# A change to a kernel

A Trainium2 kernel in raw Bass. Each change is traced through the code before it is run; then its result is given, and at the end why.

## The inputs

From the reference program:

~~~python
kernel_name = 'mk_hybrid_d2_jaxref_r8_579c6a'
~~~

The reference program's inputs, by name, type and shape:

~~~text
L0_attn_a_u: float32 [4, 1024, 128]
L0_attn_a_A_log: float32 [16]
L0_attn_a_x_proj_w: float32 [96, 128]
L0_attn_a_dt_proj_w: float32 [128, 64]
L0_attn_a_dt_proj_b: float32 [128]
L0_attn_a_D: float32 [128]
L0_attn_b_g1: float32 [128]
L0_attn_b_Wq: float32 [1024, 128]
L0_attn_b_Wkv: float32 [128, 128]
L0_attn_b_Wout: float32 [128, 1024]
L0_attn_b_g2: float32 [128]
L0_ffn_kernel: float32 [128, 128]
L0_ffn_bias: float32 [128]
L0_ffn_a: float32 [128, 16]
L0_ffn_b: float32 [16, 128]
L1_attn_a_Qw: float32 [128, 128]
L1_attn_a_Kw: float32 [128, 128]
L1_attn_a_Vw: float32 [128, 128]
L1_attn_b_Wqkv: float32 [384, 128]
L1_attn_b_bqkv: float32 [384]
L1_attn_b_Wo: float32 [128, 128]
L1_attn_b_bo: float32 [128]
L1_attn_b_wq: float32 [8]
L1_attn_b_wk: float32 [8]
L1_ffn_ln1_weight: float32 [128]
L1_ffn_ln1_bias: float32 [128]
L1_ffn_ln2_weight: float32 [128]
L1_ffn_ln2_bias: float32 [128]
L1_ffn_qkv_weight: float32 [256, 128]
L1_ffn_proj_weight: float32 [128, 128]
L1_ffn_router_weight: float32 [128, 8]
L1_ffn_moe_w1: float32 [8, 128, 512]
L1_ffn_moe_w2: float32 [8, 512, 128]
~~~

## The kernel

This version passes the check below. Parts that the changes do not touch are left out, as marked.

~~~python
from contextlib import ExitStack
import numpy as np
import concourse.bass as bass
from concourse import mybir
F32 = mybir.dt.float32
BF16 = mybir.dt.bfloat16
F16 = mybir.dt.float16
I32 = mybir.dt.int32
U32 = mybir.dt.uint32
ALU = mybir.AluOpType
ACT = mybir.ActivationFunctionType
AX = mybir.AxisListType
RMAX = bass.bass_isa.ReduceOp.max
P = 128
D = 128
BATCH, SEQ = 4, 1024
TOKENS = BATCH * SEQ
TILES = TOKENS // P
BTILES = SEQ // P
GT = 4
# ... lines 21 to 23 left out
    def __init__(self, eng, sem, base=0):
        self.eng, self.sem, self.base, self.n = eng, sem, base, 0
# ... lines 26 to 39 left out
        step(eng.scalar_tensor_tensor(out=t, in0=y, scalar=-0.5, in1=y, op0=ALU.mult, op1=ALU.mult))
        step(eng.tensor_tensor(t, t, v, ALU.mult))
        step(eng.scalar_tensor_tensor(out=y, in0=t, scalar=1.5, in1=y, op0=ALU.add, op1=ALU.mult))
class Core:
# ... lines 44 to 46 left out
        self.ident = self.sb("ident", [P, P])
# ... lines 48 to 54 left out
    def sb(self, name, shape, dt=F32, ctx=None):
        return (ctx or self.ctx).enter_context(self.nc.sbuf_tensor(name, shape, dt))
    def ps(self, name, shape, dt=F32, ctx=None):
        return (ctx or self.ctx).enter_context(self.nc.psum_tensor(name, shape, dt))
    def sem(self, name):
        self.sems.append(self.nc.alloc_semaphore(name=name))
# ... lines 61 to 67 left out
    loaded, made = core.sem("x_loaded"), core.sem("ident_made")
# ... lines 69 to 93 left out
    step(dve.scalar_tensor_tensor(out=t, in0=t, scalar=n / 4.0, in1=t, op0=ALU.mult, op1=ALU.mult))
# ... lines 95 to 105 left out
def stream_stats(core, name, src=None, twice=False):
# ... lines 107 to 126 left out
def normalise(dve, core, out, g, last_inc=None):
    for j in range(GT):
        k = bass.ds(g * GT + j, 1)
        ins = dve.tensor_scalar(out[:, j, :], core.X[:, k, :], core.rstd[:, k], core.shift[:, k], ALU.mult, ALU.add)
    return ins
def ffn(core, name, w, bias, a_t, b):
    nc = core.nc
    with ExitStack() as ctx:
        sb = lambda n, s, dt=F32: core.sb(f"{name}_{n}", s, dt, ctx)
        ps = lambda n, s: core.ps(f"{name}_{n}", s, F32, ctx)
        sem = lambda n: core.sem(f"{name}_{n}")
        W, aT, B = sb("W", [D, D]), sb("aT", [16, D]), sb("B", [16, D])
        bias4, ones = sb("bias4", [1, GT, D]), sb("ones", [1, P])
# ... lines 140 to 142 left out
        nrm, uT = sb("nrm", [P, 2, GT, D]), sb("uT", [P, 2, GT * P])
        pT, pY = ps("pT", [P, 2, GT * P]), ps("pY", [P, 2, GT * P])
        pW = ps("pW", [P, D])
        loaded, chain, absmax, allmax, ones_made, ab_made, weff_made = map(
            sem, ("loaded", "chain", "absmax", "allmax", "ones_made", "ab_made", "weff_made"))
        normed, turned, copied, product, added = map(sem, ("normed", "turned", "copied", "product", "added"))
        flat = core.X[:].rearrange("p t d -> p (t d)")
        with nc.Block() as block:
# ... lines 151 to 158 left out
            def _(pool):
                pool.memset(ones[:], 1.0).then_inc(ones_made, 1)
# ... lines 161 to 163 left out
            def _(dve):
# ... lines 165 to 177 left out
                def norm(g, u):
                    dve.wait_ge(turned, g + 1)
                    normalise(dve, core, nrm[:, u], g).then_inc(normed, 1)
                norm(0, 0)
                def body(g, u, last):
# ... lines 183 to 186 left out
                    dve.tensor_tensor(flat[:, cols], flat[:, cols], pY[:, u, :], ALU.add).then_inc(added, 1)
                steps(dve, GROUPS, 2, 2, body)
            @block.tensor
            def _(pe):
                pe.sem_inc(turned, 2)
# ... lines 192 to 194 left out
                pe.wait_ge(ones_made, 1)
                pe.wait_ge(weff_made, 1)
                def turn(g, u):
                    pe.wait_ge(normed, g + 1)
# ... lines 199 to 201 left out
                    ins.then_inc(turned, 1)
# ... lines 203 to 215 left out
            def _(act):
                act.sem_inc(copied, 2)
                def body(g, u, last):
                    act.wait_ge(turned, g + 3)
                    act.wait_ge(product, g + 1)
                    act.activation(uT[:, u, :], pT[:, u, :], ACT.Copy).then_inc(copied, 1)
                steps(act, GROUPS, 2, 0, body)
def scan_block(core, name, wbc, wdt, dtw, dtb, a_log, dvec):
    nc = core.nc
    NS = 16
    with ExitStack() as ctx:
        sb = lambda n, s, dt=F32: core.sb(f"{name}_{n}", s, dt, ctx)
        ps = lambda n, s: core.ps(f"{name}_{n}", s, F32, ctx)
# ... lines 229 to 233 left out
        nrm = sb("nrm", [P, BTILES, D])
        uT, dtT, zc, zabs, zexp, zpos = (sb(n, [P, SEQ]) for n in ("uT", "dtT", "zc", "zabs", "zexp", "zpos"))
# ... lines 236 to 244 left out
        flat = core.X[:].rearrange("p t d -> p (t d)")
        H = SEQ // 2
        with nc.Block() as block:
            @block.sync
            def _(sp):
# ... lines 250 to 254 left out
                sp.dma_start(A[:], a_log.rearrange("(o n) -> o n", o=1).to_broadcast([P, NS])).then_inc(s["loaded"], 16)
# ... lines 256 to 272 left out
            def _(dve):
# ... lines 274 to 277 left out
                dve.tensor_scalar(diagD[:], core.ident[:], dcol[:, 0:1], None, ALU.mult).then_inc(s["diag_made"], 1)
                with dve.Fori(0, BATCH) as b:
# ... lines 280 to 284 left out
                    ins.then_inc(s["normed"], 1)
# ... lines 286 to 298 left out
                    dve.tensor_tensor(du[:], delta[:], uT[:], ALU.mult).then_inc(s["du_made"], 1)
# ... lines 300 to 312 left out
                    dve.tensor_tensor(flat[:, cols], flat[:, cols], pM[:], ALU.add).then_inc(s["added"], 1)
            @block.scalar
            def _(act):
# ... lines 316 to 318 left out
                act.activation(A[:], A[:], ACT.Copy, scale=-1.0).then_inc(s["a_made"], 1)
                act.wait_ge(s["a_made"], 2)
                act.sem_inc(s["b_copied"], 1)
                with act.Fori(0, BATCH) as b:
                    step = Chain(act, s["act_chain"], b * 2)
                    act.wait_ge(s["turned"], b + 1)
                    act.activation(uT[:], pM[:], ACT.Copy).then_inc(s["u_copied"], 1)
                    act.wait_ge(s["bc_made"], b + 1)
                    act.activation(hi[:], pM[0:96, :], ACT.Copy).then_inc(s["hi_made"], 1)
                    act.wait_ge(s["dt_made"], b + 1)
                    act.activation(dtT[0:64, :], pM[0:64, :], ACT.Copy).then_inc(s["dt_copied"], 1)
# ... lines 330 to 336 left out
                    def body(n, u, last):
# ... lines 338 to 340 left out
                        act.activation(Bs[:, u, :], pB[:], ACT.Copy).then_inc(s["b_copied"], 1)
# ... lines 342 to 345 left out
                    act.activation(yT[:], pY[:], ACT.Copy).then_inc(s["y_copied"], 1)
            @block.tensor
            def _(pe):
# ... lines 349 to 353 left out
                with pe.Fori(0, BATCH) as b:
                    pe.wait_ge(s["normed"], b + 1)
# ... lines 356 to 358 left out
                    ins.then_inc(s["turned"], 1)
# ... lines 360 to 386 left out
                    def body(n, u, last):
# ... lines 388 to 391 left out
                        for h in halves:
                            ins = pe.matmul(pY[:, h], core.ident[:], yc[:, u, h], start=False, stop=last,
                                            skip_group_check=True)
                        ins.then_inc(s["summed"], 1)
                    steps(pe, NS, 2, 2, body)
                    pe.wait_ge(s["y_copied"], b + 1)
                    pe.wait_ge(s["log_made"], b + 1)
                    for k in range(BTILES):
                        ins = pe.transpose(pM[:, bass.ts(k, P)], yT[:, bass.ts(k, P)], core.ident[:])
                    ins.then_inc(s["y_turned"], 1)
def causal_mqa(core, name, g1, wq_t, wkv_t, wout_t, g2):
    nc = core.nc
    NH, DH = 16, 64
    NQ = BTILES
    HALVES = NQ * (NQ + 1)
    HB = NH // 2
    RING, LAG = 4, 3
# ... lines 409 to 415 stand in the diff
        sem = lambda n: core.sem(f"{name}_{n}")
        Wq, Wkv, Wout = sb("Wq", [D, NH * DH]), sb("Wkv", [D, 2 * DH]), sb("Wout", [P, 8, D])
        gcol, g2row = sb("gcol", [P, 1]), sb("g2row", [P, D])
# ... lines 419 to 425 stand in the diff
        qraw, qsq, qn = sb("qraw", [P, 2, NH, DH]), sb("qsq", [P, NH, DH]), sb("qn", [P, NH, DH])
# ... lines 427 to 440 stand in the diff
            out = []
            for n, (tile, row) in enumerate(tiles):
                out += [("Q", tile, row, 0), ("Q", tile, row, 1)]
                if n > 0:
                    out += [("T",) + tiles[n - 1] + (0,), ("T",) + tiles[n - 1] + (1,)]
# ... lines 446 to 451 stand in the diff
            if not last:
# ... lines 453 to 459 stand in the diff
                        slots.append([outs.pop(0)] if h < 2 * qt + 1 else outs)
                    elif prep and (prep[0][0] != "T" or now - done[prep[0][1:3]] >= 5 or now >= prep[0][1] * (prep[0][1] + 1) - 3):
                        key = prep.pop(0)
                        if key[0] == "Q":
                            done[key[1:3]] = now
                        slots.append([key])
# ... lines 466 to 483 stand in the diff
                sp.dma_start(Wkv[:], wkv_t).then_inc(s["loaded"], 16)
                sp.dma_start(Wq[:], wq_t).then_inc(s["loaded"], 16)
                sp.dma_start(gcol[:], g1.rearrange("(d o) -> d o", o=1)).then_inc(s["loaded"], 16)
                sp.dma_start(Wout[:], wout_t.rearrange("(j p) n -> p j n", p=P)).then_inc(s["loaded"], 16)
# ... lines 488 to 533 stand in the diff
                        ins = dve.tensor_scalar(nrm[:, k, :], core.X[:, t, :], core.rstd2[:, t], core.shift2[:, t],
                                                ALU.mult, ALU.add)
                    ins.then_inc(s["normed"], 1)
                def side(key, b, base, n, step):
                    kind, qt, ahead, c = key
# ... lines 539 to 549 stand in the diff
                            newton_rsqrt(dve, step, krs[:], kss[:], ktmp[:])
                            step(dve.tensor_scalar(krs[:], krs[:], UNIT, None, ALU.mult))
                            step(dve.tensor_tensor(ksq[:], kv[:, :, 0:DH],
                                                   krs[:].rearrange("p (t o) -> p t o", o=1).to_broadcast([P, BTILES, DH]),
                                                   ALU.mult))
                            dve.tensor_copy(k2[:, :, 0, 0, :], ksq[:])
                            step(dve.tensor_copy(k2[:, :, 1, 1, :], ksq[:]))
                            dve.tensor_tensor(k2[:, :, 0, 1, :], ksq[:], k2[:, :, 0, 0, :], ALU.subtract)
                            dve.tensor_tensor(k2[:, :, 1, 0, :], ksq[:], k2[:, :, 1, 1, :], ALU.subtract)\
# ... lines 559 to 568 stand in the diff
                            newton_rsqrt(dve, step, qrs[:], qss[:], qtmp[:])
                            step(dve.tensor_scalar(qrs[:], qrs[:], UNIT, None, ALU.mult))
                            if not (qt == 0 and isinstance(row, int) and row == 0):
                                dve.wait_ge(s["q_split"], 2 * (row * NQ + qt))
# ... lines 573 to 587 stand in the diff
                    side(key, 0, 0, n, step)
# ... lines 589 to 623 stand in the diff
                pe.sem_inc(s["pv_done"], RING)
# ... lines 625 to 656 stand in the diff
                    pe.wait_ge(s["exped"], row * HALVES + 2)
                    bank = pS[:, 0].rearrange("p a c -> p (a c)").bitcast(F16)
                    for v in range(2):
                        for k in range(BTILES):
                            ins = pe.transpose(bank[:, bass.ts(v * BTILES + k, P)], k2[:, k, v].rearrange("p c d -> p (c d)"),
                                               identh[:])
                    ins.then_inc(s["k_turned"], 1)
                for n, key in enumerate(first_uses):
                    if n == 6:
                        turn_keys(0)
                    side(key, 0, 0, n)
                def row(b, last):
                    def scores(qt, kt, half):
                        h = qt * (qt + 1) + 2 * kt + half
                        pe.wait_ge(s["exped"], b * HALVES + h + 1)
                        for v in range(2):
                            for c in range(2):
                                ins = pe.matmul(pS[:, half, c, :], kT[:, v, bass.ts(kt, P)],
                                                qT[:, qt, HB * half + 4 * c:HB * half + 4 * c + 4, :].rearrange("p h q -> p (h q)"),
                                                start=(v == 0), stop=(v == 1 and kt < qt))
                        if kt == qt:
                            for c in range(2):
                                ins = pe.matmul(pS[:, half, c, :], core.identb[:], below[:].rearrange("p a q -> p (a q)"),
                                                start=False, stop=True)
                        ins.then_inc(s["s_made"], 1)
# ... lines 682 to 695 stand in the diff
                    pe.wait_ge(s["k_copied"], b + 1)
# ... lines 697 to 703 stand in the diff
                                late.append((qt, kt, half))
                                if len(late) > LAG:
                                    values(*late.pop(0))
                                for key in slots[h]:
                                    side(key, b, base, n)
                                    n += 1
                                h += 1
                    for args in late:
                        values(*args)
                    if not last:
                        turn_keys(b + 1)
# ... lines 715 to 721 stand in the diff
        with nc.Block() as block:
            @block.vector
            def _(dve):
                with dve.Fori(0, GROUPS) as g:
                    for j in range(GT):
                        t = bass.ds(g * GT + j, 1)
                        ins = dve.tensor_scalar(kv[:, j, :], OUT[:, t, :], core.rstd[:, t], core.shift[:, t], ALU.mult, ALU.add)
                    step = Chain(dve, chain, g * 3)
                    step(ins)
                    step(dve.tensor_tensor(kv[:, GT:2 * GT, :], kv[:, 0:GT, :],
                                           g2row[:].rearrange("p (o d) -> p o d", o=1).to_broadcast([P, GT, D]), ALU.mult))
                    ts = bass.ds(g * GT, GT)
                    step(dve.tensor_tensor(core.X[:, ts, :], core.X[:, ts, :], kv[:, GT:2 * GT, :], ALU.add))
def causal_single(core, name, qw, kw, vw):
    nc = core.nc
    NQ = BTILES
    SCALE = float(D) ** -0.5
    with ExitStack() as ctx:
        sb = lambda n, s, dt=F32: core.sb(f"{name}_{n}", s, dt, ctx)
        ps = lambda n, s: core.ps(f"{name}_{n}", s, F32, ctx)
        sem = lambda n: core.sem(f"{name}_{n}")
        Wq, Wk, Wv = sb("Wq", [D, D]), sb("Wk", [D, D]), sb("Wv", [D, D])
        hide = sb("hide", [P, P])
        nrm, uT, qT, kT, V = (sb(n, [P, SEQ]) for n in ("nrm", "uT", "qT", "kT", "V"))
        probs, pT = sb("probs", [P, 2, SEQ]), sb("pT", [P, SEQ])
        top, ntop, rowsum, inv = (sb(n, [P, NQ]) for n in ("top", "ntop", "rowsum", "inv"))
        pS, pT_, pO = ps("pS", [P, 2, SEQ]), ps("pTp", [P, SEQ]), ps("pO", [P, 2, 512])
        names = ("loaded hide_made normed turned u_copied q_made q_copied k_made k_copied v_made v_copied "
                 "s_made maxed scaled exped t_made t_copied o_made inverted added").split()
        s = dict(zip(names, map(sem, names)))
        with nc.Block() as block:
            @block.sync
            def _(sp):
                for t, a in ((Wq, qw), (Wk, kw), (Wv, vw)):
                    sp.dma_start(t[:], a).then_inc(s["loaded"], 16)
            @block.gpsimd
            def _(pool):
                pool.memset(hide[:], 0.0).then_inc(s["hide_made"], 1)
                pool.wait_ge(s["hide_made"], 1)
                pool.affine_select(out=hide[:], in_=hide[:], compare_op=ALU.is_ge, fill=-1e30, base=0,
                                   pattern=[[-1, P]], channel_multiplier=1).then_inc(s["hide_made"], 1)
            @block.vector
            def _(dve):
                dve.sem_inc(s["t_copied"], 1)
                dve.sem_inc(s["added"], 2)
                with dve.Fori(0, BATCH) as b:
# ... lines 768 to 771 left out
                    ins.then_inc(s["normed"], 1)
                    dve.wait_ge(s["k_made"], b + 1)
                    dve.tensor_copy(kT[:], pS[:, 1, :]).then_inc(s["k_copied"], 1)
                    def biggest(qt):
                        it = b * NQ + qt
                        dve.wait_ge(s["s_made"], it + 1)
# ... lines 778 to 783 left out
                    for qt in range(NQ):
# ... lines 785 to 789 left out
                        dve.tensor_copy(pT[:, 0:P * (qt + 1)], pT_[:, 0:P * (qt + 1)]).then_inc(s["t_copied"], 1)
                        dve.wait_ge(s["exped"], it + 3)
                        dve.reciprocal(inv[:, qt:qt + 1], rowsum[:, qt:qt + 1]).then_inc(s["inverted"], 1)
# ... lines 793 to 798 left out
            def _(act):
                act.sem_inc(s["exped"], 2)
                with act.Fori(0, BATCH) as b:
                    act.wait_ge(s["turned"], b + 1)
                    act.activation(uT[:], pS[:, 0, :], ACT.Copy).then_inc(s["u_copied"], 1)
                    act.wait_ge(s["q_made"], b + 1)
                    act.activation(qT[:], pS[:, 0, :], ACT.Copy).then_inc(s["q_copied"], 1)
                    act.wait_ge(s["v_made"], b + 1)
                    act.activation(V[:], pT_[:], ACT.Copy).then_inc(s["v_copied"], 1)
                    for qt in range(NQ):
# ... lines 809 to 812 left out
                        act.activation(probs[:, qt % 2, 0:w], pS[:, qt % 2, 0:w], ACT.Exp, bias=ntop[:, qt:qt + 1],
                                       scale=SCALE, accum_out=rowsum[:, qt:qt + 1]).then_inc(s["exped"], 1)
            @block.tensor
            def _(pe):
# ... lines 817 to 820 left out
                with pe.Fori(0, BATCH) as b:
                    halves = (slice(0, 512), slice(512, SEQ))
                    pe.wait_ge(s["normed"], b + 1)
                    pe.wait_ge(s["exped"], b * NQ + 2)
                    for k in range(BTILES):
                        ins = pe.transpose(pS[:, 0, bass.ts(k, P)], nrm[:, bass.ts(k, P)], core.ident[:])
                    ins.then_inc(s["turned"], 1)
# ... lines 828 to 834 left out
                    pe.wait_ge(s["t_copied"], b * NQ + 1)
# ... lines 836 to 839 left out
                    pe.wait_ge(s["k_copied"], b + 1)
                    def scores(qt):
                        pe.wait_ge(s["exped"], b * NQ + qt + 1)
# ... lines 843 to 848 left out
                        pe.matmul(pS[:, qt % 2, w - P:w], core.ident[:], hide[:], start=False, stop=True,
                                  skip_group_check=True).then_inc(s["s_made"], 1)
                    scores(0)
                    for qt in range(NQ):
# ... lines 853 to 855 left out
                        pe.wait_ge(s["exped"], it + 3)
                        if qt == 0:
                            pe.wait_ge(s["v_copied"], b + 1)
# ... lines 859 to 868 left out
class Experts:
    NE, TOP, FFN = 8, 2, 512
    CAP = 1280
    ROWS = NE * CAP
    HD, NKV = 8, 8
# ... lines 874 to 876 left out
        self.core = core
# ... lines 878 to 901 left out
def experts(core, name, ex):
    nc = core.nc
    NE, CAP, HD, NKV, QW = ex.NE, ex.CAP, ex.HD, ex.NKV, ex.QW
    sem = lambda n: core.sem(f"{name}_{n}")
    with ExitStack() as top:
# ... lines 907 to 912 left out
        with ExitStack() as ctx:
# ... lines 914 to 918 left out
            with nc.Block() as block:
                @block.gpsimd
                def _(pool):
# ... lines 922 to 926 left out
                    pool.wait_ge(scattered, 16 * 2 * TILES)
        expert_products(core, name, ex)
        with ExitStack() as ctx:
            G = core.sb(f"{name}_G", [P, 2, TILES, D], F32, ctx)
# ... lines 931 to 954 left out
def row_attention(core, name, ex, HA):
    nc = core.nc
    HD, NKV, QW = ex.HD, ex.NKV, ex.QW
    with ExitStack() as ctx:
        sb = lambda n, s, dt=F32: core.sb(f"{name}_{n}", s, dt, ctx)
        ps = lambda n, s: core.ps(f"{name}_{n}", s, F32, ctx)
# ... lines 961 to 966 left out
        loaded, widened, bias_made, bias_kept, folded = map(sem, ("loaded", "widened", "bias_made", "bias_kept", "folded"))
        with ExitStack() as sub:
            nrm = core.sb(f"{name}_nrm", [P, 2, GT, D], F32, sub)
            uT = core.sb(f"{name}_uT", [P, 2, GT * P], F32, sub)
            pT = core.ps(f"{name}_pT", [P, 2, GT * P], F32, sub)
            pY = core.ps(f"{name}_pY", [P, 2, GT * QW], F32, sub)
            normed, turned, copied, product, kept = map(sem, ("q_normed", "q_turned", "q_copied", "q_product", "q_kept"))
            with nc.Block() as block:
# ... lines 975 to 981 left out
                def _(dve):
                    dve.sem_inc(kept, 2)
                    dve.wait_ge(loaded, 64)
                    dve.tensor_copy(bwide[:], bcol[:].to_broadcast([D, P])).then_inc(widened, 1)
# ... lines 986 to 988 left out
                    dve.tensor_scalar(W[:], W[:], wcol[:, 0:1], None, ALU.mult).then_inc(folded, 1)
                    def norm(g, u):
                        dve.wait_ge(turned, g + 1)
# ... lines 992 to 995 left out
                        ins.then_inc(normed, 1)
# ... lines 997 to 1007 left out
                def _(pe):
                    pe.sem_inc(turned, 2)
# ... lines 1010 to 1012 left out
                    pe.wait_ge(folded, 1)
                    def turn(g, u):
                        pe.wait_ge(normed, g + 1)
# ... lines 1016 to 1018 left out
                        ins.then_inc(turned, 1)
# ... lines 1020 to 1037 left out
        with ExitStack() as sub:
# ... lines 1039 to 1046 left out
            with nc.Block() as block:
                @block.vector
                def _(dve):
# ... lines 1050 to 1052 left out
                    with dve.Fori(0, BTILES) as j:
# ... lines 1054 to 1063 left out
                        for s in range(BATCH):
                            n = s + 1
                            view = prod[:, s, :, 0:n * NKV * HD].rearrange("p r (x d) -> p r x d", d=HD)
# ... lines 1067 to 1086 left out
                        for s in range(BATCH):
                            for r in range(2):
                                n = s + 1
                                view = vprod[:, s, r, 0:n * NKV * HD].rearrange("p (t g d) -> p g d t", t=n, g=NKV)
# ... lines 1091 to 1100 left out
        with ExitStack() as sub:
# ... lines 1102 to 1104 left out
            pT = core.ps(f"{name}_pT2", [P, 2, GT * P], F32, sub)
            pY = core.ps(f"{name}_pY2", [P, 2, GT * P], F32, sub)
            staged, turned, copied, product, kept, hidden = map(
# ... lines 1108 to 1154 left out
def router(core, name, ex, HA, X2, logits):
    nc, NE = core.nc, ex.NE
    with ExitStack() as ctx:
        wrow, brow = (core.sb(f"{name}_{n}", [P, D], F32, ctx) for n in ("ln2w", "ln2b"))
        R = core.sb(f"{name}_R", [D, NE], F32, ctx)
        nrm = core.sb(f"{name}_rnrm", [P, 2, GT, D], F32, ctx)
        xT = core.sb(f"{name}_rxT", [P, 2, GT * P], F32, ctx)
        pT = core.ps(f"{name}_rpT", [P, 2, GT * P], F32, ctx)
        pL = core.ps(f"{name}_rpL", [P, 2, 512], F32, ctx)
        loaded, turned, copied, product, chain, kept, made = map(
# ... lines 1165 to 1225 left out
def routing(core, name, ex, logits, gate, slot_in, slot_out):
    nc, NE, CAP = core.nc, ex.NE, ex.CAP
    TE = TILES * NE
    with ExitStack() as ctx:
        sb = lambda n, s, dt=F32: core.sb(f"{name}_{n}", s, dt, ctx)
        before, ones = sb("before", [P, P]), sb("ones", [P, P])
# ... lines 1232 to 1238 left out
        m1, m2, idx, total, keep, slot = m
# ... lines 1240 to 1312 left out
def expert_products(core, name, ex):
    nc, NE, CAP, FFN = core.nc, ex.NE, ex.CAP, ex.FFN
    CT, FC = CAP // P, FFN // P
    CH = ((0, 4), (4, 4), (8, 2))
    with ExitStack() as ctx:
        sb = lambda n, s, dt=F32: core.sb(f"{name}_{n}", s, dt, ctx)
        W1, W2 = sb("W1", [P, 2, FFN]), sb("W2", [P, 2, FC, D])
        rows, xT = sb("rows", [P, 2, CT, D]), sb("xT", [P, CAP])
        hT, y = sb("hT", [P, FC, CAP]), sb("y", [P, 2, CT, D])
        pT = core.ps(f"{name}_epT", [P, 2, 512], F32, ctx)
        pH = core.ps(f"{name}_epH", [P, 4, 512], F32, ctx)
        pO = core.ps(f"{name}_epO", [P, 2, 512], F32, ctx)
# ... lines 1325 to 1409 left out
def full_attention(core, name, wqkv_t, bqkv, wo_t, bo, wq, wk):
    nc = core.nc
    NH, DH, SL, NP_ = 16, 8, 64, 8
    NQ = BTILES
# ... lines 1414 to 1417 left out
    with ExitStack() as ctx:
        sb = lambda n, s, dt=F32: core.sb(f"{name}_{n}", s, dt, ctx)
        ps = lambda n, s: core.ps(f"{name}_{n}", s, F32, ctx)
# ... lines 1421 to 1423 left out
        nrm, uT = sb("nrm", [P, BTILES, D]), sb("uT", [P, SEQ])
# ... lines 1425 to 1431 left out
        V1 = sb("V1", [P, BTILES, NH, DH + 1])
        mxh, mx, mr = sb("mxh", [P, 2, NQ, 2, 2]), sb("mx", [P, NQ, 2]), sb("mr", [P, NQ, 2])
        OT, osum = sb("OT", [P, 512]), sb("osum", [P, 16])
        Z, ZT = sb("Z", [P, BTILES, NH, DH]), sb("ZT", [P, BTILES, P])
        p2, p1 = ps("p2", [P, 4, 512]), ps("p1", [P, 2, 512])
        pT, pO = ps("pT", [P, 512]), ps("pO", [P, 512])
# ... lines 1438 to 1453 left out
        with nc.Block() as block:
            @block.sync
            def _(sp):
                row = lambda a, n: a.rearrange("(o c) -> o c", o=1).to_broadcast([P, n])
# ... lines 1458 to 1469 left out
                act.sem_inc(s["exped"], 2)
                act.sem_inc(s["o_used"], 1)
# ... lines 1472 to 1512 left out
            def _(dve):
# ... lines 1514 to 1524 left out
                CH = 3 + 13 + 1 + 5 * NP_ + NP_
                with dve.Fori(0, BATCH) as b:
# ... lines 1527 to 1552 left out
                    flat = qkv[:, :, D:2 * D]
# ... lines 1554 to 1569 left out
                    for pr in range(NP_):
                        dve.wait_ge(s["kq_turned"], b * 16 + 2 * pr + 1)
                        bank = p2[:, (2 * pr) % 4, :].bitcast(BF16)
# ... lines 1573 to 1593 left out
                    def outputs(pr):
                        dve.wait_ge(s["t_made"], b * NT + at[("O", pr)] + 1)
                        view = pT[:].rearrange("p (q c d) -> p q c d", q=4, c=4)
                        step(dve.reciprocal(osum[:].rearrange("p (q c o) -> p q c o", q=4, o=1), view[:, :, :, DH:DH + 1]))
                        r = osum[:].rearrange("p (q a h o) -> p h q a o", q=4, a=2, o=1)
                        v = pT[:].rearrange("p (q a h d) -> p h q a d", q=4, a=2, h=2)
                        for half in range(2):
                            ins = dve.tensor_tensor(Z[:, 4 * half:4 * half + 4, 2 * pr:2 * pr + 2, :], v[:, half, :, :, 0:DH],
                                                    r[:, half].to_broadcast([P, 4, 2, DH]), ALU.mult)
                        ins.then_inc(s["t_used"], 1)
# ... lines 1604 to 1629 left out
                pe.sem_inc(s["pv_done"], 4)
# ... lines 1631 to 1777 left out
        core = Core(nc, ctx)
# ... lines 1779 to 1812 left out
~~~

## The check

Each version is built for the chip and then run in the instruction-level simulator with its race detector on. The run must end, and the outputs must be finite and agree with the reference within bounds. A version can fail by a data race, a semaphore race, a deadlock, NaN or inf, wrong values, a read of memory that it has not written, or a refusal by the build. The simulator fills memory that was never written with NaN and refuses most reads of bytes that still belong to an earlier tile. The race detector takes semaphore waits and drains, with what follows from them, as order. Queue order serves between TensorE's matmuls and transposes, except in the row-tile case below; on another engine it does not order a compute instruction's write after an earlier compute instruction's read, whatever the distance. It also counts as data races, when nothing orders them, two engines on one PSUM bank and 32-partition quadrant, reads included; two matmuls from different row tiles of one tiling mode into one bank and quadrant; and two Pool instructions in which different Q7 cores both read or both write the same 16 partitions, the cores being counted from each operand's start partition. A wait on an engine's compute instruction covers its earlier compute instructions. Most reads of SBUF or PSUM bytes last written under another tensor's name are refused, padding included.

## Change 1, to the kernel above

~~~diff
--- before.py
+++ after.py
@@ -409,7 +409,6 @@
     UNIT = 1024.0
     BELOW = -(2.0 ** 23)
     EARLY = 3
-    OB = ((0, 7), (7, 14), (14, 16))
     with ExitStack() as ctx:
         sb = lambda n, s, dt=F32: core.sb(f"{name}_{n}", s, dt, ctx)
         ps = lambda n, s: core.ps(f"{name}_{n}", s, F32, ctx)
@@ -419,7 +418,7 @@
         identh = sb("identh", [P, P], F16)
         below = sb("below", [P, 4, P], BF16)
         nrm, uT = sb("nrm", [P, BTILES, D]), sb("uT", [P, SEQ])
-        kv, V1 = sb("kv", [P, BTILES, 2 * DH]), sb("V1", [P, BTILES, DH + 1])
+        kv, V = sb("kv", [P, BTILES, 2 * DH]), sb("V", [P, BTILES, DH])
         ksq, kss, krs, ktmp = sb("ksq", [P, BTILES, DH]), sb("kss", [P, BTILES]), sb("krs", [P, BTILES]), sb("ktmp", [P, BTILES])
         k2 = sb("k2", [P, BTILES, 2, 2, DH], F16)
         kT = sb("kT", [P, 2, SEQ], F16)
@@ -427,14 +426,14 @@
         q2 = sb("q2", [P, 2, NH, 2, DH], F16)
         qss, qrs, qtmp = (sb(n, [P, NH]) for n in ("qss", "qrs", "qtmp"))
         qT = sb("qT", [P, NQ, NH, P], F16)
-        pT = sb("pT", [P, RING, HB, P])
-        osum, on, oT = sb("osum", [P, NH]), sb("on", [P, NH, DH]), sb("oT", [P, 8, P])
+        pT = sb("pT", [P, RING, 2, 512])
+        sums, ones = sb("sums", [P, 2, 2, 2, 512]), sb("ones", [P, DH])
+        oraw, oT = sb("oraw", [P, 2, 512]), sb("oT", [P, 2, 4, P])
         OUT = sb("OUT", [P, TILES, D])
         pS = ps("pS", [P, 2, 2, 512])
-        pO = ps("pO", [P, 3, 512])
-        pX = ps("pX", [P, 512])
-        pXh = pX[:].bitcast(F16)
-        names = ("loaded folded below_made ones_made normed k_split k_turned k_copied s_made exped pv_done o_used "
+        pO = ps("pO", [P, 2, 512])
+        pX = ps("pX", [P, 2, 512])
+        names = ("loaded folded below_made ones_made normed k_split k_turned k_copied s_made exped pv_done o_taken summed_even summed_odd "
                  "px_made px_used q_scaled q_split v_copied chain").split()
         s = dict(zip(names, map(sem, names)))
         def queries(tiles):
@@ -446,6 +445,8 @@
             return out + [("T",) + tiles[-1] + (0,), ("T",) + tiles[-1] + (1,)]
         def row_start(row):
             return [("U", 0, row, 0), ("U", 0, row, 1), ("KV", 0, row, 0), ("KV", 0, row, 1)]
+        def outputs(qt):
+            return [("S", qt, 0, 0), ("S", qt, 0, 1), ("G", qt, 0, 0)]
         first_uses = row_start(0) + queries([(t, 0) for t in range(EARLY)])
         def plan(last):
             prep = queries([(t, 0) for t in range(EARLY, NQ)])
@@ -453,7 +454,7 @@
                 prep += row_start(1) + queries([(t, 1) for t in range(EARLY)])
             slots, done = [], {}
             for qt in range(NQ):
-                outs = [(k, qt - 1, 0, 0) for k in "EFG"] if qt > 0 else []
+                outs = outputs(qt - 1) if qt > 0 else []
                 for h in range(2 * (qt + 1)):
                     now = len(slots)
                     if outs and (h >= LAG or h == 2 * qt + 1):
@@ -466,18 +467,32 @@
                     else:
                         slots.append([])
             slots[-1] = slots[-1] + prep
-            return slots, [(k, NQ - 1, 0, 0) for k in "EFG"]
+            return slots, outputs(NQ - 1)
         plans = {last: plan(last) for last in (False, True)}
         flat = {last: [u for sl in plans[last][0] for u in sl] + plans[last][1] for last in plans}
         for qt in range(EARLY, NQ):
             assert all(any(("T", qt, 0, 1) in sl for sl in plans[last][0][:qt * (qt + 1)]) for last in plans)
         FIRST, USES = len(first_uses), len(flat[False])
-        def oslot(h):
-            return pO[:, h // 7, (h % 7) * (DH + 1):(h % 7) * (DH + 1) + DH + 1]
+        assert FIRST % 2 == 0 and USES % 2 == 0
+        def splits(last):
+            out = {}
+            for h, uses in enumerate(plans[last][0]):
+                for kind, qt, ahead, c in uses:
+                    if kind == "Q" and c == 1:
+                        turned = next(k for k, u in enumerate(plans[last][0]) if ("T", qt, ahead, 0) in u)
+                        out.setdefault(min(h + 3, turned), []).append((qt, ahead))
+            return out
         def rows(eng, body):
             with eng.Fori(0, BATCH - 1) as b:
                 body(b, False)
             body(BATCH - 1, True)
+        def add_up(eng, b, qt, h, done):
+            part, total = pT[:, h % RING], sums[:, qt % 2, h % 2]
+            if h - qt * (qt + 1) < 2:
+                eng.tensor_tensor(total, part, part, ALU.max).then_inc(s[done], 1)
+            else:
+                eng.wait_ge(s[done], b * (HALVES // 2) + h // 2 + 2)
+                eng.tensor_tensor(total, total, part, ALU.add).then_inc(s[done], 1)
         with nc.Block() as block:
             @block.sync
             def _(sp):
@@ -488,46 +503,70 @@
                 sp.dma_start(g2row[:], g2.rearrange("(o d) -> o d", o=1).to_broadcast([P, D])).then_inc(s["loaded"], 16)
             @block.gpsimd
             def _(pool):
-                pool.memset(V1[:, :, DH:DH + 1], 1.0).then_inc(s["ones_made"], 1)
+                pool.memset(ones[:], 1.0).then_inc(s["ones_made"], 1)
                 pool.memset(below[:], 0.0).then_inc(s["below_made"], 1)
                 pool.wait_ge(s["below_made"], 1)
                 pool.affine_select(out=below[:], in_=below[:], compare_op=ALU.is_ge, fill=BELOW, base=0,
                                    pattern=[[0, 4], [1, P]], channel_multiplier=-1).then_inc(s["below_made"], 1)
+                pool.sem_inc(s["summed_odd"], 2)
                 def split(n, par):
                     pool.wait_ge(s["q_scaled"], n + 1)
-                    pool.tensor_copy(q2[:, par, :, 0, :], qn[:]).then_inc(s["q_split"], 1)
+                    pool.tensor_tensor(q2[:, par, :, 0, :], qn[:], qn[:], ALU.max).then_inc(s["q_split"], 1)
                     pool.wait_ge(s["q_split"], 2 * n + 1)
                     pool.tensor_tensor(q2[:, par, :, 1, :], qn[:], q2[:, par, :, 0, :], ALU.subtract).then_inc(s["q_split"], 1)
-                with pool.Fori(0, TILES // 2) as pair:
-                    for u in range(2):
-                        split(2 * pair + u, u)
+                for t in range(EARLY):
+                    split(t, t % 2)
+                def row(b, last):
+                    when = splits(last)
+                    for qt in range(NQ):
+                        for k in range(2 * (qt + 1)):
+                            h = qt * (qt + 1) + k
+                            for tile, ahead in when.get(h, []):
+                                split((b + ahead) * NQ + tile, tile % 2)
+                            if k % 2 == 1:
+                                pool.wait_ge(s["exped"], b * HALVES + h + 3)
+                                add_up(pool, b, qt, h, "summed_odd")
+                rows(pool, row)
             @block.scalar
             def _(act):
                 act.sem_inc(s["exped"], 2)
+                act.sem_inc(s["o_taken"], 1)
                 def keys(b):
                     act.wait_ge(s["k_turned"], b + 1)
                     act.activation(kT[:].rearrange("p a c -> p (a c)"), pS[:, 0].rearrange("p a c -> p (a c)").bitcast(F16),
                                    ACT.Copy).then_inc(s["k_copied"], 1)
                 keys(0)
+                def take(b, last, qt):
+                    act.wait_ge(s["pv_done"], b * HALVES + (qt + 1) * (qt + 2) + RING)
+                    if qt > 0:
+                        act.wait_ge(s["px_used"], FIRST + b * USES + flat[last].index(("S", qt - 1, 0, 1)) + 3)
+                    else:
+                        act.wait_ge(s["px_used"], FIRST + b * USES + 2)
+                    act.activation(oraw[:].rearrange("p a c -> p (a c)"), pO[:].rearrange("p a c -> p (a c)"), ACT.Copy)\
+                       .then_inc(s["o_taken"], 1)
                 def row(b, last):
                     for h in range(HALVES):
                         act.wait_ge(s["s_made"], b * HALVES + h + 1)
                         act.wait_ge(s["pv_done"], b * HALVES + h + 1)
-                        act.activation(pT[:, h % RING].rearrange("p h q -> p (h q)"),
+                        act.wait_ge(s["summed_odd" if h % 2 else "summed_even"], b * (HALVES // 2) + h // 2 + 1)
+                        act.activation(pT[:, h % RING].rearrange("p a c -> p (a c)"),
                                        pS[:, h % 2].rearrange("p a c -> p (a c)"), ACT.Exp, scale=16.0 / UNIT ** 2)\
                            .then_inc(s["exped"], 1)
+                        if h in [qt * (qt + 1) + LAG - 1 for qt in range(1, NQ)]:
+                            take(b, last, [qt for qt in range(1, NQ) if h == qt * (qt + 1) + LAG - 1][0] - 1)
+                    take(b, last, NQ - 1)
                     if not last:
                         keys(b + 1)
                 rows(act, row)
             @block.vector
             def _(dve):
-                dve.sem_inc(s["px_used"], 1)
-                dve.sem_inc(s["o_used"], 1)
+                dve.sem_inc(s["px_used"], 2)
+                dve.sem_inc(s["summed_even"], 2)
                 dve.tensor_copy(identh[:], core.ident[:])
                 dve.wait_ge(s["loaded"], 16 * 5)
                 dve.tensor_scalar(Wkv[:], Wkv[:], gcol[:, 0:1], None, ALU.mult)
                 dve.tensor_scalar(Wq[:], Wq[:], gcol[:, 0:1], None, ALU.mult).then_inc(s["folded"], 1)
-                CH = (3 + 13 + 3) + NQ * (3 + 13 + 1) + NQ
+                CH = (3 + 13 + 3) + NQ * (3 + 13 + 1)
                 def norm_rows(row):
                     for k in range(BTILES):
                         t = bass.ds(row * BTILES + k, 1)
@@ -539,11 +578,11 @@
                     row = b + ahead
                     dve.wait_ge(s["px_made"], base + n + 1)
                     if kind == "U":
-                        dve.tensor_copy(uT[:, bass.ts(c, 512)], pX[:]).then_inc(s["px_used"], 1)
+                        dve.tensor_copy(uT[:, bass.ts(c, 512)], pX[:, n % 2]).then_inc(s["px_used"], 1)
                     elif kind == "KV":
-                        dve.tensor_copy(kv[:, 4 * c:4 * c + 4, :].rearrange("p t c -> p (t c)"), pX[:]).then_inc(s["px_used"], 1)
+                        dve.tensor_copy(kv[:, 4 * c:4 * c + 4, :].rearrange("p t c -> p (t c)"), pX[:, n % 2]).then_inc(s["px_used"], 1)
                         if c == 1:
-                            dve.wait_ge(s["px_used"], base + n + 2)
+                            dve.wait_ge(s["px_used"], base + n + 3)
                             step(dve.tensor_tensor(ksq[:], kv[:, :, 0:DH], kv[:, :, 0:DH], ALU.mult))
                             step(dve.tensor_reduce(kss[:], ksq[:], AX.X, ALU.add))
                             step(dve.tensor_scalar(kss[:], kss[:], 1e-24, None, ALU.max))
@@ -559,10 +598,10 @@
                                .then_inc(s["k_split"], 1)
                     elif kind == "Q":
                         raw = qraw[:, qt % 2]
-                        dve.tensor_copy(raw[:, HB * c:HB * c + HB, :].rearrange("p h d -> p (h d)"), pX[:])\
+                        dve.tensor_copy(raw[:, HB * c:HB * c + HB, :].rearrange("p h d -> p (h d)"), pX[:, n % 2])\
                            .then_inc(s["px_used"], 1)
                         if c == 1:
-                            dve.wait_ge(s["px_used"], base + n + 2)
+                            dve.wait_ge(s["px_used"], base + n + 3)
                             step(dve.tensor_tensor(qsq[:], raw, raw, ALU.mult))
                             step(dve.tensor_reduce(qss[:], qsq[:], AX.X, ALU.add))
                             step(dve.tensor_scalar(qss[:], qss[:], 1e-24 / 256, None, ALU.max))
@@ -573,15 +612,15 @@
                             dve.tensor_tensor(qn[:], raw, qrs[:].rearrange("p (h o) -> p h o", o=1).to_broadcast([P, NH, DH]),
                                               ALU.mult).then_inc(s["q_scaled"], 1)
                     elif kind == "T":
-                        dve.tensor_copy(qT[:, qt, HB * c:HB * c + HB, :].rearrange("p h q -> p (h q)"), pXh)\
+                        dve.tensor_copy(qT[:, qt, HB * c:HB * c + HB, :].rearrange("p h q -> p (h q)"), pX[:, n % 2].bitcast(F16))\
                            .then_inc(s["px_used"], 1)
-                    elif kind in "EF":
-                        half = "EF".index(kind)
-                        dve.tensor_copy(oT[:, 4 * half:4 * half + 4, :].rearrange("p j q -> p (j q)"), pX[:])\
+                    elif kind == "S":
+                        dve.wait_ge(s["o_taken"], b * NQ + qt + 2)
+                        dve.tensor_tensor(oT[:, c].rearrange("p j q -> p (j q)"), oraw[:, c], pX[:, n % 2], ALU.divide)\
                            .then_inc(s["px_used"], 1)
                     else:
                         dve.tensor_copy(OUT[:, bass.ds(b * BTILES + qt, 1), :].rearrange("p t d -> p (t d)"),
-                                        pX[:, 0:D]).then_inc(s["px_used"], 1)
+                                        pX[:, n % 2, 0:D]).then_inc(s["px_used"], 1)
                 norm_rows(0)
                 step = Chain(dve, s["chain"])
                 for n, key in enumerate(first_uses):
@@ -589,35 +628,26 @@
                 BEFORE = step.n
                 def row(b, last):
                     step = Chain(dve, s["chain"], BEFORE + b * CH)
-                    dve.tensor_copy(V1[:, :, 0:DH], kv[:, :, DH:2 * DH]).then_inc(s["v_copied"], 1)
+                    dve.tensor_copy(V[:], kv[:, :, DH:2 * DH]).then_inc(s["v_copied"], 1)
                     if not last:
                         norm_rows(b + 1)
                     slots, tail = plans[last]
                     base, n, h = FIRST + b * USES, 0, 0
                     for qt in range(NQ):
                         for k in range(2 * (qt + 1)):
-                            if k == LAG - 1:
-                                heads_out(b, qt - 1, step)
+                            if k % 2 == 1:
+                                sum_even(b, qt, h - 1)
                             for key in slots[h]:
                                 side(key, b, base, n, step)
                                 n += 1
                             h += 1
-                    heads_out(b, NQ - 1, step)
                     for key in tail:
                         side(key, b, base, n, step)
                         n += 1
                     assert last or step.n == CH
-                def heads_out(b, qt, step):
-                    dve.wait_ge(s["pv_done"], b * HALVES + (qt + 1) * (qt + 2) + RING)
-                    for n, (h0, h1) in enumerate(OB):
-                        view = pO[:, n, 0:(h1 - h0) * (DH + 1)].rearrange("p (h c) -> p h c", c=DH + 1)
-                        ins = dve.reciprocal(osum[:, h0:h1].rearrange("p (h o) -> p h o", o=1), view[:, :, DH:DH + 1])
-                    step(ins)
-                    for n, (h0, h1) in enumerate(OB):
-                        view = pO[:, n, 0:(h1 - h0) * (DH + 1)].rearrange("p (h c) -> p h c", c=DH + 1)
-                        r = osum[:, h0:h1].rearrange("p (h o) -> p h o", o=1).to_broadcast([P, h1 - h0, DH])
-                        ins = dve.tensor_tensor(on[:, h0:h1, :], view[:, :, 0:DH], r, ALU.mult)
-                    ins.then_inc(s["o_used"], 1)
+                def sum_even(b, qt, h):
+                    dve.wait_ge(s["exped"], b * HALVES + h + 3)
+                    add_up(dve, b, qt, h, "summed_even")
                 rows(dve, row)
             @block.tensor
             def _(pe):
@@ -625,32 +655,35 @@
                 pe.wait_ge(s["folded"], 1)
                 pe.wait_ge(s["ones_made"], 1)
                 pe.wait_ge(s["below_made"], 2)
-                onf = on[:].rearrange("p h d -> p (h d)")
                 def side(key, b, base, n):
                     kind, qt, ahead, c = key
                     row = b + ahead
                     pe.wait_ge(s["px_used"], base + n + 1)
+                    bank = pX[:, n % 2]
                     if kind == "U":
                         pe.wait_ge(s["normed"], row + 1)
                         for j in range(4):
-                            ins = pe.transpose(pX[:, bass.ts(j, P)], nrm[:, 4 * c + j, :], core.ident[:])
+                            ins = pe.transpose(bank[:, bass.ts(j, P)], nrm[:, 4 * c + j, :], core.ident[:])
                     elif kind == "KV":
                         for j in range(4):
-                            ins = pe.matmul(pX[:, bass.ts(j, P)], uT[:, bass.ts(4 * c + j, P)], Wkv[:], start=True, stop=True)
+                            ins = pe.matmul(bank[:, bass.ts(j, P)], uT[:, bass.ts(4 * c + j, P)], Wkv[:], start=True, stop=True)
                     elif kind == "Q":
-                        ins = pe.matmul(pX[:], uT[:, bass.ts(qt, P)], Wq[:, bass.ts(c, 512)], start=True, stop=True)
+                        ins = pe.matmul(bank, uT[:, bass.ts(qt, P)], Wq[:, bass.ts(c, 512)], start=True, stop=True)
                     elif kind == "T":
                         pe.wait_ge(s["q_split"], 2 * (row * NQ + qt + 1))
                         for j in range(HB):
-                            ins = pe.transpose(pXh[:, bass.ts(j, P)], q2[:, qt % 2, HB * c + j].rearrange("p c d -> p (c d)"), identh[:])
-                    elif kind in "EF":
-                        pe.wait_ge(s["o_used"], b * NQ + qt + 2)
-                        for j in range(4):
-                            k = 4 * "EF".index(kind) + j
-                            ins = pe.transpose(pX[:, bass.ts(j, P)], onf[:, bass.ts(k, P)], core.ident[:])
+                            place = j // 2 + 4 * (j % 2)
+                            ins = pe.transpose(bank.bitcast(F16)[:, bass.ts(place, P)],
+                                               q2[:, qt % 2, HB * c + j].rearrange("p c d -> p (c d)"), identh[:])
+                    elif kind == "S":
+                        pe.wait_ge(s["summed_odd" if c else "summed_even"], b * (HALVES // 2) + (qt + 1) * (qt + 2) // 2 + 2)
+                        for par in range(2):
+                            ins = pe.matmul(bank[64 * par:64 * par + 64, :], ones[:], sums[:, qt % 2, c, par, :],
+                                            start=True, stop=True)
                     else:
+                        pe.wait_ge(s["px_used"], base + n + 2)
                         for j in range(8):
-                            ins = pe.matmul(pX[:, 0:D], oT[:, j, :], Wout[:, j, :], start=(j == 0), stop=(j == 7))
+                            ins = pe.matmul(bank[:, 0:D], oT[:, j // 4, j % 4, :], Wout[:, j, :], start=(j == 0), stop=(j == 7))
                     ins.then_inc(s["px_made"], 1)
                 def turn_keys(row):
                     pe.wait_ge(s["k_split"], row + 1)
@@ -682,14 +715,13 @@
                     def values(qt, kt, half):
                         h = qt * (qt + 1) + 2 * kt + half
                         if kt == 0 and half == 0:
-                            pe.wait_ge(s["o_used"], b * NQ + qt + 1)
+                            pe.wait_ge(s["o_taken"], b * NQ + qt + 1)
                             if qt == 0:
                                 pe.wait_ge(s["v_copied"], b + 1)
                         pe.wait_ge(s["exped"], b * HALVES + h + 3)
-                        for j in range(HB):
-                            head = HB * half + j
-                            ins = pe.matmul(oslot(head), pT[:, h % RING, j, :], V1[:, kt, :],
-                                            start=(kt == 0 and head % 7 == 0), stop=(kt == qt), skip_group_check=True)
+                        for par in range(2):
+                            ins = pe.matmul(pO[64 * par:64 * par + 64, half, :], V[:, kt, :], pT[:, h % RING, par, :],
+                                            start=(kt == 0), stop=(kt == qt), skip_group_check=True)
                         ins.then_inc(s["pv_done"], 1)
                     slots, tail = plans[last]
                     base, n, h, late = FIRST + b * USES, 0, 0, []
@@ -697,7 +729,7 @@
                     for qt in range(NQ):
                         key = ("T", qt, 0, 1)
                         if qt >= EARLY:
-                            pe.wait_ge(s["px_used"], base + flat[last].index(key) + 2)
+                            pe.wait_ge(s["px_used"], base + flat[last].index(key) + 3)
                         for kt in range(qt + 1):
                             for half in range(2):
                                 scores(qt, kt, half)
@@ -715,7 +747,7 @@
                     for key in tail:
                         side(key, b, base, n)
                         n += 1
-                pe.wait_ge(s["px_used"], FIRST + 1)
+                pe.wait_ge(s["px_used"], FIRST + 2)
                 rows(pe, row)
         stream_stats(core, f"{name}_out", src=OUT)
         chain = sem("last_chain")
~~~

### Trace

1. The diff in its order.
 - `OB` goes. `V1` becomes `V` [P,8,64].
 - `pT` is reshaped to [P,4,2,512]. `osum` and `on` go; `sums`, `ones`, `oraw` and a reshaped `oT` come.
 - `pO` falls from 3 banks to 2, and `pX` grows from 1 to 2. Semaphores `o_taken`, `summed_even` and `summed_odd` are new; `o_used` goes.
 - `outputs` gives S, S, G. `splits` and `add_up` are new, with a parity assert.
 - Pool: ones memset, max as a copy, splits placed by half, odd sums.
 - ACT: waits on sums, and `take` copies pO to oraw.
 - DVE: `px_used` starts at 2, its waits become +3, even sums are added, S divides, and `heads_out` goes with `CH` reduced.
 - PE: two-bank `pX`, a new head placement in T, S by ones matmuls, G from oT, and values as V-stationary matmuls.

2. Space. PSUM is pS 4 + pO 2 + pX 2 = 8 banks, the same as 4+3+1. SBUF removes about 8.3 KB and adds about 25 KB. The printed tiles of this function sum to about 150,300 bytes, and core.X adds 16,384. That is far below 208 KiB.

3. Does the two-bank pX protocol hold? FIRST = 4+12 = 16. USES = 20+16+24 = 60 for a normal row, so both are even and bank `n % 2` alternates across rows. PE use n waits `base + n + 1`; after use n-2 the value is 2+base+n-1, the same number. The DVE self-waits and PE's qT wait use `+ 3`, which is completion of the named use. `pe.wait_ge(s["px_used"], FIRST + 2)` = 18 covers every first use.

4. Does any use consume its immediate predecessor's copy? KV c=0 reads uT columns 0..511, written by U c=0 two uses before; KV c=1 likewise follows U c=1. Q tile 0 reads the U c=0 half. G reads both S results, and it alone has the extra `base + n + 2`, which equals completion of n-1. The gap left by the looser protocol is covered there.

5. Head order. T puts head j at `j // 2 + 4 * (j % 2)`, so block c of pS holds the heads of parity c. values writes `pO[64*par + d, half, i*128+q]` = head 8·half+2i+par. Its flat row is 512·half+128i+64par+d, which is Wout[:, 4·half+i] at partition 64par+d. G uses `oT[:, j // 4, j % 4, :]` with `Wout[:, j, :]`: equal. S sums `sums[:, qt % 2, c, par, :]` over the keys into the same partitions and columns. h % 2 is the half because qt(qt+1)+2kt is even.

6. Are two start flags in one bank harmful? The outputs sit on partitions 0–63 and 64–127. The Trainium skill's PSUM page states that the first-matmul clear covers the bank times the quadrants written, and that different column tiles may share a bank. Both matmuls use all 128 rows, so no row-tile clash arises. The two halves accumulate independently.

7. Sum counters. HALVES = 72, so 36 per parity per row. `add_up` at h waits `36b + h//2 + 2`, which is 2 plus all earlier adds. ACT before exp(h) waits `h//2 + 1`: add(h-4) leaves 2+(h//2-2)+1, the same. h=0 and h=2 wait 1 and 2, met by the initial 2. Readers wait exped `h + 3`, i.e. exp(h) done. PE's S waits (qt+1)(qt+2)/2+2: for qt=0 it is 3, for qt=7 38. Both match.

8. The max step writes sums without a wait. Can it overtake PE's read for qt-2? S(qt-2) lies in the slots of qt-1, before scores of qt. Pool waits on exp(h), which waited on `s_made`, incremented by PE after that S matmul. DVE itself waited `px_made` for S. Across rows, S(6) is in row slots and S(7) in the tail, before the next row's scores. Ordered both ways.

9. `take`. For qt-1 it follows exp at h0+2, waiting pv_done through h0-1. PE issues values(h0-1) at slot h0+2, needing only scores(h0+2) and exp(h0-1). S begins at k=3, so DVE's `o_taken` wait (b*8+qt+2, counting the initial 1) is met afterwards. values of the next qt start at slot h0+3 and wait for the take. oraw reuse waits the previous S c=1 at index+3; qt=0 waits `FIRST + b*USES + 2`, the prior tail finished. The last take needs the flushed values and the previous S c=1, and `keys` follows it, while PE's turn_keys needs only exped and k_split. No circle.

10. Pool splits now sit between odd sums. Could DVE block on q_split while Pool needs a later exp? Q c=1 at slot x has its split at min(x+3, T slot). With one key per slot the next Q c=1 is at x+2 or later. Pool before x+3 waits for exps up to x+2 at most, whose scores PE reaches first. T comes at least five slots later, or earlier under the deadline clause, where the minimum with `turned` puts the split at T's own slot. At slot 71 Pool has only awaited exp(69), and PE has already issued scores(71). For exp(h), DVE's sum of h-4 is done before the sides of slot h-3. This closes.

11. Order of splits and q2 reuse. Q and T slots both rise, so tiles are split in order 3..7, then ahead 0..2, matching `q_scaled >= n+1`. q2 parity n is rewritten after Q(n+2), which PE issues after T(n). qn is guarded by `q_split >= 2*(row*NQ+qt)`.

12. Other reuse. V is rewritten at the next row after tail px_made, which follows all values. kv is rewritten after V's copy through v_copied, PE and px_made. oT is rewritten after a px_made later than the previous G. The DVE chain loses exactly the NQ steps of `heads_out`, so `step.n == CH` stands.

13. Operands. Pool touches only SBUF. The S divide has one PSUM and one SBUF input, allowed by the PSUM page. F16 transposes fill aligned pairs. ones is written before PE's `ones_made` wait; sums is first written by max, never read unwritten. Divide support in the builder is not shown as a problem; the Trainium skill describes a hardware divide for reciprocal.

14. Nothing found fails. The riskiest new access is ACT's overwrite of the pT slot that Pool and DVE also read; `act.wait_ge(s["summed_odd" if h % 2 else "summed_even"], ...)` closes it at exactly add(h-4). The forecast is a pass, with residual doubt over the builder's view of divide and the two extra semaphores.

Verdict before the run: it passes the check (chance of passing: 85 in 100).

### Result

The version was refused by the build.

~~~text
AssertionError: tensor_tensor on nc.gpsimd: max with in0 dt.float32, in1 dt.float32 and out dt.float16 has no Pool-engine datapath: with a floating-point out the Pool engine runs only pow, or add, subtract and mult on floating-point inputs (neuron-cc: NCC_IBIR766 "the Pool engine only supports pow/add/subtract/mult for float TensorTensor", or NCC_IXCG966 / NCC_IXCG083 when in0 is a 32- or 64-bit integer); use nc.vector.tensor_tensor
  line 1823, in program: causal_mqa(core, "mqa", w["mqa_g1"], w["mqa_wq_t"], w["mqa_wkv_t"], w["mqa_wout_t"], w["mqa_g2"])
  line 504, in causal_mqa: @block.gpsimd
  line 518, in _: split(t, t % 2)
  line 514, in split: pool.tensor_tensor(q2[:, par, :, 0, :], qn[:], qn[:], ALU.max).then_inc(s["q_split"], 1)
~~~

## Trying a fix

The build refuses a Pool `tensor_tensor` with max, float32 inputs and a float16 output: with a floating-point output Pool runs only pow, add, subtract and mult. The stack leads through `split(t, t % 2)` to `pool.tensor_tensor(q2[:, par, :, 0, :], qn[:], qn[:], ALU.max)`. The change put that max in place of the working `pool.tensor_copy`; both inputs are `qn`, so it is only a copy with a rounding to float16. The same slip stands in `add_up`: `eng.tensor_tensor(total, part, part, ALU.max)` is also run by Pool for `summed_odd`, float32 throughout, and would be refused next. A repair can supply a copy that Pool runs, with the same operands and increments. `tensor_copy` does so in both places; in `add_up` it serves DVE as well, so the helper stays shared. Moving the work to DVE would change the engine that raises the counters.

~~~diff
--- before.py
+++ after.py
@@ -490,5 +490,5 @@
             part, total = pT[:, h % RING], sums[:, qt % 2, h % 2]
             if h - qt * (qt + 1) < 2:
-                eng.tensor_tensor(total, part, part, ALU.max).then_inc(s[done], 1)
+                eng.tensor_copy(total, part).then_inc(s[done], 1)
             else:
                 eng.wait_ge(s[done], b * (HALVES // 2) + h // 2 + 2)
@@ -512,5 +512,5 @@
                 def split(n, par):
                     pool.wait_ge(s["q_scaled"], n + 1)
-                    pool.tensor_tensor(q2[:, par, :, 0, :], qn[:], qn[:], ALU.max).then_inc(s["q_split"], 1)
+                    pool.tensor_copy(q2[:, par, :, 0, :], qn[:]).then_inc(s["q_split"], 1)
                     pool.wait_ge(s["q_split"], 2 * n + 1)
                     pool.tensor_tensor(q2[:, par, :, 1, :], qn[:], q2[:, par, :, 0, :], ALU.subtract).then_inc(s["q_split"], 1)
~~~

Both max calls become copies with unchanged shapes, dtypes, waits and increments, so no counter or space total moves. The copy into `q2` is the line that passed before the change, and the remaining Pool operations are subtract and add. The `sums` copy keeps the bytes exactly. What remains is a second fault that the refusal hid: the builder's view of `ALU.divide` on DVE, or an order among the new semaphores that the trace misjudged. Recounting those found none, so a pass is likely. Chance of passing: 84 in 100.

The patched version was refused by the build.

~~~text
DOES NOT COMPILE: (TensorTensor: I-3260)Source Kernel "kernel:"File "kernel.py",line 619 [INTERNAL_ERROR] [NCC_IXCG966] Instruction engine check failed (DVE)
 6# 0x00005588B32A859B in bin/walrus_driver
[cut]
~~~

### A second try, on top of the first

The first try's cause held: the Pool refusal is gone, and a fault that it hid now shows. The compiler refuses a DVE TensorTensor at line 619 with NCC_IXCG966; the message is cut after the stack. Counting from the hunk that starts at 612, line 619 is the change's `ALU.divide` in branch `"S"`; the engine check does not take it on DVE. The repair has to form `oraw / pX` from operations that DVE runs: a reciprocal, as the removed `heads_out` had, then a multiply. The reciprocal lands in `oT[:, c]`, so no tile is added; `step` orders the multiply behind it, and the multiply alone raises `px_used`. Two S uses for each `qt` make 2 * 8 = 16 more chain steps a row, which `CH` must count, since `step.n == CH` is asserted. No other divide is printed.

~~~diff
--- before.py
+++ after.py
@@ -567,5 +567,5 @@
                 dve.tensor_scalar(Wkv[:], Wkv[:], gcol[:, 0:1], None, ALU.mult)
                 dve.tensor_scalar(Wq[:], Wq[:], gcol[:, 0:1], None, ALU.mult).then_inc(s["folded"], 1)
-                CH = (3 + 13 + 3) + NQ * (3 + 13 + 1)
+                CH = (3 + 13 + 3) + NQ * (3 + 13 + 1) + 2 * NQ
                 def norm_rows(row):
                     for k in range(BTILES):
@@ -617,5 +617,7 @@
                     elif kind == "S":
                         dve.wait_ge(s["o_taken"], b * NQ + qt + 2)
-                        dve.tensor_tensor(oT[:, c].rearrange("p j q -> p (j q)"), oraw[:, c], pX[:, n % 2], ALU.divide)\
+                        quotient = oT[:, c].rearrange("p j q -> p (j q)")
+                        step(dve.reciprocal(quotient, pX[:, n % 2]))
+                        dve.tensor_tensor(quotient, oraw[:, c], quotient, ALU.mult)\
                            .then_inc(s["px_used"], 1)
                     else:
~~~

Reciprocal from PSUM and multiply on DVE both occurred in the removed code, so the engine check should take them. `oT` is written no earlier than before, after `px_made`, which covers the previous G. `px_used` still comes last, so the bank and `oraw` stay held until both are read. The chain gains 16 steps and `CH` the same 16. Still untested are the race detector's view of the new semaphores and the two-half matmuls, with moderate weight. Chance of passing: 82 in 100.

The patched version passed the check.

The patched version passes, which confirms the cure for both refusals; it was not run on a chip. It gives up only the single-instruction divide, for two instructions with a chain wait between them. No message named the max in `add_up`, but the rule in the first message covers it, since Pool would run it with float32 inputs and a float32 output. "the remaining Pool operations are subtract and add" holds only for `tensor_tensor`: Pool also runs `memset`, `affine_select` and `tensor_copy`.

## Why change 1 failed

Two rules of the build decide the case; the first message states one, and the other is read from the second. Pool runs no `tensor_tensor` max with a floating-point output. DVE takes no two-tensor divide: the second message names a DVE TensorTensor by its line and not by its operation, and the pass with `ALU.mult` in that place bears the reading out. Before the change `pool.tensor_copy` made the high half, and `heads_out` divided by way of `dve.reciprocal` and `ALU.mult`.

On a chip. The build refuses this version, so no program exists and nothing reaches a chip.

The trace in hindsight. Step 13 went wrong. It settled the Pool operands with "Pool touches only SBUF", which checks the memory but not the operation. Neither `ALU.max` call was tested against what Pool can execute, though step 1 had noted "max as a copy".

The same step let `ALU.divide` through because the Trainium skill's VectorE page describes a hardware divide inside reciprocal. That does not establish a two-tensor divide, and the second run refused it. The diff itself showed the known form: it removed a `dve.reciprocal` followed by `ALU.mult` and put the divide in their place.

Step 14 kept doubt for divide, rightly, and for the semaphore count, but none for the Pool operation. The recounts of FIRST = 16, USES = 60 and 36 additions per parity in steps 3 and 7 stand, and the patched version passes with them.

To carry over. When a change puts a new `tensor_tensor` operation on an engine, or a helper takes the engine as an argument, check the ALU operation together with the input and output dtypes for each engine that runs it. By these runs, a `tensor_tensor` max with a floating-point output on Pool and a two-tensor divide on DVE are refused, while `tensor_copy` on Pool and a reciprocal with a multiply on DVE are accepted. A refusal shows only the first fault, so check the other new operations before the next run.
